# A change to a kernel

A Trainium2 kernel in raw Bass. Each change is traced through the code before it is run; then its result is given, and at the end why.

## The inputs

From the reference program:

~~~python
kernel_name = 'mk_hybrid_d1_jaxref_r4_0a09bd'
~~~

The reference program's inputs, by name, type and shape:

~~~text
L0_attn_a_sequence: float32 [1, 4096, 256]
L0_attn_a_A: float32 [256, 16]
L0_attn_a_W_B: float32 [16, 256]
L0_attn_a_b_B: float32 [16]
L0_attn_a_W_C: float32 [16, 256]
L0_attn_a_b_C: float32 [16]
L0_attn_a_W_Delta: float32 [1, 256]
L0_attn_a_b_Delta: float32 [1]
L0_attn_a_bias_Delta: float32 [1]
L0_attn_b_Wq: float32 [256, 256]
L0_attn_b_bq: float32 [256]
L0_attn_b_Wk: float32 [256, 256]
L0_attn_b_bk: float32 [256]
L0_attn_b_Wv: float32 [256, 256]
L0_attn_b_bv: float32 [256]
L0_attn_b_Wo: float32 [256, 256]
L0_attn_b_bo: float32 [256]
L0_ffn_theta: float32 [256, 256]
L0_ffn_phi: float32 [256, 256]
L0_ffn_theta_noise: float32 [256, 256]
L0_ffn_phi_noise: float32 [256, 256]
~~~

## The kernel

This version passes the check below. Parts that the changes do not touch are left out, as marked.

~~~python
from contextlib import ExitStack
import numpy as np
import concourse.bass as bass
from concourse import mybir
F32 = mybir.dt.float32
BF16 = mybir.dt.bfloat16
ACT = mybir.ActivationFunctionType
ALU = mybir.AluOpType
AXX = mybir.AxisListType.X
P = 128
S = 4096
D = 256
DH = D // P
NT = S // P
TPC = 4
CH = TPC * P
NC = S // CH
NS = 16
CPT = P // NS
# ... lines 20 to 24 left out
H = 16
DK = D // H
EPS = 1e-5
NPART = 3
Q_SLOTS = (0, 0, 0, 1, 1, 2)
# ... lines 30 to 59 left out
def make_sems(nc, ctx, stage, names):
    return [ctx.enter_context(nc.semaphore(f"{stage}_{n}")) for n in names.split()]
def looped(eng, n, body):
    with eng.Fori(0, n - 1) as i:
        body(i, True)
    body(n - 1, False)
def later(n):
    return not isinstance(n, int) or n > 0
def ends_apart(eng, n, body):
    body(0, True, False)
    with eng.Fori(1, n - 1) as i:
        body(i, False, False)
    body(n - 1, False, True)
# ... lines 73 to 79 left out
        last = nc.vector.bn_aggr(mem.mv[:, t, :], mem.six[:, t, :])
    last.then_inc(done, 1)
def norm_tiles(nc, mem, chunk, done):
    for k in range(TPC):
        t = chunk * TPC + k
        last = nc.vector.tensor_scalar(mem.xn[:, k, :], mem.x[:, t, :], mem.mv[:, t, 0:1],
                                       mem.rstd[:, t, 0:1], ALU.subtract, ALU.mult)
    last.then_inc(done, 1)
def transpose_chunk(nc, out, src, ident):
    for h in range(DH):
        for k in range(TPC):
            last = nc.tensor.transpose(out[:, h, k * P:(k + 1) * P], src[:, k, h * P:(h + 1) * P], ident[:])
    return last
def norm_and_project(nc, mem, io):
    with ExitStack() as ctx:
        def sb(name, shape, dt):
            return ctx.enter_context(nc.sbuf_tensor(name, shape, dt))
# ... lines 97 to 100 left out
        xnt = sb("np_xnt", [P, DH, CH], F32)
        rest = sb("np_rest", [P, DH, CH], F32)
        soft = sb("np_soft", [P, S], F32)
        std = sb("np_std", [P, NT, 1], F32)
        tp = ctx.enter_context(nc.psum_tensor("np_tp", [P, DH, CH], F32))
# ... lines 106 to 110 left out
        x_loaded = make_sems(nc, ctx, "np", "x0 x1 x2 x3")
        with nc.Block() as block:
# ... lines 113 to 146 left out
            def _(dve):
# ... lines 148 to 167 left out
                def chunk(i, more):
                    dve.wait_ge(t_ready, i + 1)
                    if more:
                        norm_tiles(nc, mem, i + 1, xn_ready)
                    dve.wait_ge(mid_ready, i + 1)
                    nc.vector.tensor_tensor(mem.xp[:, 2, :, bass.ts(i, CH)], rest[:], mem.xp[:, 1, :, bass.ts(i, CH)],
                                            ALU.subtract).then_inc(lo_ready, 1)
                    dve.wait_ge(proj_ready, i + 1)
                    for n, dst in enumerate((mem.b_rep, mem.c_rep, mem.delta)):
                        last = nc.vector.tensor_scalar(dst[:, bass.ts(i, CH)], pb[:, n, :], bias[:, n:n + 1], None,
                                                       ALU.add)
                    last.then_inc(proj_read, 1)
# ... lines 180 to 186 left out
            def _(act):
# ... lines 188 to 191 left out
                with act.Fori(0, NC) as i:
# ... lines 193 to 196 left out
                    nc.scalar.activation(mem.xp[:, 0, :, bass.ts(i, CH)], xnt[:], ACT.Copy).then_inc(hi_ready, 1)
                    act.wait_ge(rest_ready, i + 1)
                    nc.scalar.activation(mem.xp[:, 1, :, bass.ts(i, CH)], rest[:], ACT.Copy).then_inc(mid_ready, 1)
# ... lines 200 to 204 left out
            def _(pe):
                pe.wait_ge(consts, 1)
                pe.wait_ge(loaded, 48)
                pe.wait_ge(xn_ready, 1)
                transpose_chunk(nc, tp, mem.xn, mem.ident).then_inc(t_ready, 1)
                def chunk(i, more):
                    pe.wait_ge(xnt_ready, i + 1)
                    for n in range(3):
                        for h in range(DH):
                            last = nc.tensor.matmul(pb[:, n, :], w_bcd[:, h, n, :], xnt[:, h, :],
                                                    start=(h == 0), stop=(h == DH - 1))
                    last.then_inc(proj_ready, 1)
                    if more:
                        pe.wait_ge(xn_ready, i + 2)
                        pe.wait_ge(proj_read, i + 1)
                        transpose_chunk(nc, tp, mem.xn, mem.ident).then_inc(t_ready, 1)
                looped(pe, NC, chunk)
def selective_scan(nc, mem):
    with ExitStack() as ctx:
        def sb(name, shape, dt):
            return ctx.enter_context(nc.sbuf_tensor(name, shape, dt))
# ... lines 226 to 234 left out
        (xr_ready, w_done, decay_ready, u_done, scan_done, carry_saved, hc_done, y_done, y_copied, y_turned,
         x_added, act_passed, pool_passed) = make_sems(
            nc, ctx, "ss", "xr w decay u scan carry hc y ycopied yturned xadded actpassed poolpassed")
        with nc.Block() as block:
            @block.tensor
            def _(pe):
# ... lines 241 to 255 left out
                def chunk(c, first, last_chunk):
# ... lines 257 to 280 left out
            def _(act):
                act.sem_inc(scan_done, 2)
                act.sem_inc(y_turned, 1)
                def copy_y(k):
                    act.wait_ge(y_done, k * NJH + 2)
                    act.wait_ge(y_turned, k)
                    nc.scalar.activation(ysb[:], yb[:], ACT.Copy).then_inc(y_copied, 1)
                def chunk(c, first, last_chunk):
                    for j in range(NJ):
                        wait_apart(act, scan_done, c * NJ + j + 1, act_passed)
                        nc.scalar.activation(decay[:, j % 2, :], mem.delta[:, bass.ts(c, SC)], ACT.Exp,
                                             scale=mem.a_scale[:, j:j + 1]).then_inc(decay_ready, 1)
                        if j % NJH == 2 and not (first and j < NJH):
                            copy_y(c * DH + j // NJH)
# ... lines 295 to 297 left out
            def _(dve):
                dve.sem_inc(w_done, 2)
                dve.sem_inc(x_added, 1)
                def add_y(k, tile, half):
                    dve.wait_ge(y_turned, k + 1)
                    xs = mem.x[:, bass.ds(tile, TPS), half * P:(half + 1) * P]
                    nc.vector.tensor_tensor(xs, ty[:], xs, ALU.add).then_inc(x_added, 1)
                def times_b(c, j, n):
                    dve.wait_ge(xr_ready, n + 1)
                    nc.vector.tensor_tensor(w[:, j % 2, :], xr[:, j % 2, :], mem.b_rep[:, bass.ts(c, SC)],
                                            ALU.mult).then_inc(w_done, 1)
                def chunk(c, first, last_chunk):
                    for j in range(NJ):
# ... lines 311 to 313 left out
                        nc.vector.scalar_tensor_tensor(u[:, b, :], decay[:, b, :], -1.0, w[:, b, :], ALU.add,
                                                       ALU.mult).then_inc(u_done, 1)
# ... lines 316 to 322 left out
                        nc.vector.tensor_tensor_scan(st[:, b, :], decay[:, b, :], u[:, b, :], mem.carry[:, j:j + 1],
                                                     ALU.mult, ALU.add).then_inc(scan_done, 1)
# ... lines 325 to 333 left out
            def _(pool):
                pool.sem_inc(carry_saved, NJ)
                pool.sem_inc(hc_done, 2)
                pool.sem_inc(y_done, 2)
                def chunk(c, first, last_chunk):
                    for j in range(NJ):
                        n, b = c * NJ + j, j % 2
                        wait_apart(pool, scan_done, n + 3, pool_passed)
                        nc.gpsimd.tensor_copy(mem.carry[:, j:j + 1], st[:, b, SC - 1:SC]).then_inc(carry_saved, 1)
                        wait_apart(pool, y_done, n + 1, pool_passed)
                        nc.gpsimd.tensor_tensor(hc[:, b, :], st[:, b, :], mem.c_rep[:, bass.ts(c, SC)],
                                                ALU.mult).then_inc(hc_done, 1)
                ends_apart(pool, NSC, chunk)
def ffn_weights(nc, mem, io):
    with ExitStack() as ctx:
        def sb(name, shape, dt):
            return ctx.enter_context(nc.sbuf_tensor(name, shape, dt))
        ang = sb("angle", [P, DH, 2, D], F32)
        noise = sb("angle_noise", [P, DH, 2, D], F32)
        turns = sb("angle_turns", [P, DH, 2, D], F32)
        loaded, step, ready = make_sems(nc, ctx, "fw", "loaded step ready")
        with nc.Block() as block:
            @block.sync
            def _(sp):
                for n, (w, e) in enumerate(((io.theta, io.theta_noise), (io.phi, io.phi_noise))):
                    sp.dma_start(ang[:, :, n, :], w.rearrange("(h p) o -> p h o", p=P)).then_inc(loaded, 16)
                    sp.dma_start(noise[:, :, n, :], e.rearrange("(h p) o -> p h o", p=P)).then_inc(loaded, 16)
            @block.vector
            def _(dve):
                steps = Chain(dve, step)
                dve.wait_ge(loaded, 64)
# ... lines 365 to 372 left out
                nc.vector.tensor_scalar(ang[:], ang[:], PI_IN, -PI_IN, ALU.min, ALU.max).then_inc(ready, 1)
# ... lines 374 to 377 left out
def ffn(nc, mem, stage, out=None):
    with ExitStack() as ctx:
        def sb(name, shape):
            return ctx.enter_context(nc.sbuf_tensor(f"{stage}_{name}", shape, F32))
        UT = 2
        NU = NT // UT
        xn = sb("xn", [P, 2, UT, D])
        xnt = sb("xnt", [P, 2, DH, UT * P])
        sq = sb("sq", [P, 2, UT, 2, D])
        amp = sb("amp", [P, 2, UT, D])
        std = sb("std", [P, NT, 1])
        tp = ctx.enter_context(nc.psum_tensor(f"{stage}_tp", [P, 2, DH, UT * P], F32))
        ri = ctx.enter_context(nc.psum_tensor(f"{stage}_ri", [P, 2, UT, 2, D], F32))
        (std_ready, rstd_ready, xn_ready, t_ready, xnt_ready, ri_ready, sq_ready, sum_ready, amp_ready, x_ready,
         stats_done, stored, dve_passed) = make_sems(
            nc, ctx, stage, "std rstd xn t xnt ri sq sum amp x stats stored passed")
        with nc.Block() as block:
            @block.scalar
            def _(act):
                act.wait_ge(stats_done, 1)
                nc.scalar.activation(std[:], mem.mv[:, :, 1:2], ACT.Sqrt, bias=mem.eps[:, 0:1]).then_inc(std_ready, 1)
                def copy_turned(u, b):
                    act.wait_ge(t_ready, u + 1)
                    if later(u - 1):
                        act.wait_ge(ri_ready, u - 1)
                    nc.scalar.activation(xnt[:, b], tp[:, b], ACT.Copy).then_inc(xnt_ready, 1)
# ... lines 404 to 408 left out
                def pair(i, first, last_pair):
                    for b in range(2):
                        u = 2 * i + b
                        if not (last_pair and b == 1):
                            copy_turned(u + 1, 1 - b)
                        if not (first and b == 0):
                            roots(u - 1, 1 - b)
                        act.wait_ge(ri_ready, u + 1)
                        if later(u - 1):
                            act.wait_ge(amp_ready, u - 1)
                        nc.scalar.activation(sq[:, b], ri[:, b], ACT.Square).then_inc(sq_ready, 1)
# ... lines 420 to 423 left out
            def _(dve):
                def normalise(u, b):
                    if later(u - 1):
                        dve.wait_ge(t_ready, u - 1)
                    for k in range(UT):
                        t = u * UT + k
                        last = nc.vector.tensor_scalar(xn[:, b, k, :], mem.x[:, t, :], mem.mv[:, t, 0:1],
                                                       mem.rstd[:, t, 0:1], ALU.subtract, ALU.mult)
                    last.then_inc(xn_ready, 1)
                def add_amp(u, b):
                    dve.wait_ge(amp_ready, u + 1)
                    xs = mem.x[:, bass.ts(u, UT), :]
                    nc.vector.tensor_tensor(xs, xs, amp[:, b], ALU.add).then_inc(x_ready, 1)
                def stats(u):
# ... lines 438 to 441 left out
                def pair(i, first, last_pair):
                    for b in range(2):
                        u = 2 * i + b
                        if not last_pair:
                            normalise(u + 2, b)
                        if not (first and b == 0):
                            add_amp(u - 1, 1 - b)
                        dve.wait_ge(sq_ready, u + 1)
                        nc.vector.tensor_tensor(sq[:, b, :, 0, :], sq[:, b, :, 0, :], sq[:, b, :, 1, :],
                                                ALU.add).then_inc(sum_ready, 1)
                        if not (first and b == 0):
                            stats(u - 1)
                aggregate_stats(nc, mem, stats_done)
                dve.wait_ge(std_ready, 1)
                nc.vector.reciprocal(mem.rstd[:], std[:]).then_inc(rstd_ready, 1)
                dve.wait_ge(rstd_ready, 1)
# ... lines 458 to 463 left out
            def _(pe):
                def turn(u, b):
                    pe.wait_ge(xn_ready, u + 1)
                    if later(u - 1):
                        pe.wait_ge(xnt_ready, u - 1)
                    for h in range(DH):
                        for k in range(UT):
                            last = nc.tensor.transpose(tp[:, b, h, k * P:(k + 1) * P], xn[:, b, k, h * P:(h + 1) * P],
                                                       mem.ident[:])
                    last.then_inc(t_ready, 1)
                def pair(i, first, last_pair):
                    for b in range(2):
                        u = 2 * i + b
                        pe.wait_ge(xnt_ready, u + 1)
                        if later(u - 1):
                            pe.wait_ge(sq_ready, u - 1)
                        for k in range(UT):
                            for h in range(DH):
                                last = nc.tensor.matmul(ri[:, b, k, :, :], xnt[:, b, h, k * P:(k + 1) * P],
                                                        mem.w_ffn[:, h, :], start=(h == 0), stop=(h == DH - 1))
                        last.then_inc(ri_ready, 1)
                        if not last_pair:
                            turn(u + 2, b)
                turn(0, 0)
                turn(1, 1)
                ends_apart(pe, NU // 2, pair)
            if out is not None:
                @block.sync
                def _(sp):
                    ov = out.rearrange("a (t p) d -> (a p) t d", p=P)
                    with sp.Fori(0, NC) as i:
                        sp.wait_ge(x_ready, 2 * i + 2)
                        sp.dma_start(ov[:, bass.ts(i, TPC), :], mem.x[:, bass.ts(i, TPC), :]).then_inc(stored, 16)
                    sp.wait_ge(stored, 16 * NC)
def attention_project(nc, mem, io):
# ... lines 499 to 628 stand in the diff
            return ctx.enter_context(nc.sbuf_tensor(name, shape, dt))
        q_rows = sb("q_rows", [P, 2, S], BF16)
        k_rows = sb("k_rows", [P, 2, S], BF16)
        v_ones = sb("v_ones", [P, 2, NKT, VW], F32)
        prob = sb("prob", [P, PBUF, QH], F32)
        acc_sb = sb("acc_sb", [P, 2, CH], F32)
        part_max = sb("part_max", [P, QT, NC], F32)
        neg_max = sb("neg_max", [P, QT], F32)
        neg_rest = sb("neg_rest", [P, QT], F32)
        neg_parts = sb("neg_parts", [P, NPART, NT], BF16)
        max_rows = sb("max_rows", [NPART * NT, P], BF16)
        sc = ctx.enter_context(nc.psum_tensor("scores", [P, SB, CH], F32))
        acc = ctx.enter_context(nc.psum_tensor("acc", [P, CH], F32))
        mx = ctx.enter_context(nc.psum_tensor("max_scores", [P, 2, 2, CH], F32))
        (rows_loaded, ones_set, v_ready, max_ready, max_read, neg_ready, max_copied, max_moved, passed,
         s_ready, exp_done, pv_done, acc_read, split_step, stored0, stored1) = make_sems(
# ... lines 645 to 651 stand in the diff
            return (2 * h + half) * SLOTS + m + (1 if m >= TURN_AT else 0)
        def pair_bank(h, half, m):
            if isinstance(h, int) and (h, half) == (0, 0):
                return (m + 1) % 2
            return (half * SLOTS + m + (1 if m >= TURN_AT else 0)) % 2
        def turn_slot(h, half, last):
            return (2 * h + half + 1) * SLOTS + (0 if last else TURN_AT)
        def turned(half, last):
            bank = ((half + 1) * SLOTS + (0 if last else TURN_AT)) % 2
            return mx[:, bank, 0, :].bitcast(BF16)[0:NPART * NT, 0:P]
        def heads(eng, body):
            body(0, 0, True, False)
            with eng.Fori(0, (H - 2) // 2) as pair:
                body(2 * pair + 1, 1, False, False)
                body(2 * pair + 2, 0, False, False)
            body(H - 1, 1, False, True)
        with nc.Block() as block:
            @block.sync
            def _(sp):
# ... lines 671 to 678 stand in the diff
                        sp.dma_start(mem.att_t[bass.ds(h * DK, DK), half * QH + j * CH:half * QH + (j + 1) * CH],
                                     acc_sb[32 * j:32 * j + DK, half, :]).then_inc(stored[half], 16)
                    sp.dma_start(mem.sums[bass.ds(h * NC + half * 4, 4), :],
                                 acc_sb[DK:DK + 97:32, half, :]).then_inc(stored[half], 16)
                def move_max(h, half, par):
                    sp.wait_ge(max_copied, 2 * h + half + 1)
                    for n in range(NPART):
                        sp.dma_start(q_rows[KR + n:KR + n + 1, par, half * QH:(half + 1) * QH]
                                     .rearrange("o (t q) -> o t q", q=P),
                                     max_rows[n * NT + half * QT:n * NT + (half + 1) * QT, :]).then_inc(max_moved, 16)
                def head(h, par, first, last):
                    if not last:
                        if first:
                            sp.wait_ge(max_ready, 2)
                        else:
                            sp.wait_ge(s_ready, h * (4 * STEPS))
                        load(h + 1, 1 - par)
                    if not first:
                        store(h - 1, 1)
                    move_max(h, 1, par)
                    store(h, 0)
                    if not last:
                        move_max(h + 1, 0, 1 - par)
                load(0, 0)
                move_max(0, 0, 0)
                heads(sp, head)
                store(H - 1, 1)
                for s in stored:
                    sp.wait_ge(s, 16 * 5 * H)
            @block.gpsimd
            def _(pool):
# ... lines 710 to 715 left out
                def copy_v(h, par):
                    nc.gpsimd.tensor_copy(v_ones[:, par, :, 0:DK], mem.v[:, :, bass.ds(h * DK, DK)]).then_inc(v_ready, 1)
                copy_v(0, 0)
                copy_v(1, 1)
                with pool.Fori(0, (H - 2) // 2) as pair:
                    for par in range(2):
                        pool.wait_ge(pv_done, (2 * pair + par + 1) * STEPS)
                        copy_v(2 * pair + 2 + par, par)
            @block.tensor
            def _(pe):
                def max_unit(h, half, par, n):
                    t, c = n // NC, n % NC
                    if n == 0 and half == 0:
                        pe.wait_ge(rows_loaded, (h + 1) * LOAD)
# ... lines 730 to 755 left out
                def scores(h, par, t, j):
                    half, kt, n = t // NKT, t % NKT, 4 * t + j
                    if kt == 0 and j == 0:
                        pe.wait_ge(max_moved, (2 * h + half + 1) * 16 * NPART)
# ... lines 760 to 764 left out
                    nc.tensor.matmul(sc[:, n % SB, :], k_rows[0:KM, par, kt * P:(kt + 1) * P],
                                     q_rows[0:KM, par, q0:q0 + CH], start=True, stop=True).then_inc(s_ready, 1)
                def weigh(h, par, t):
                    half, kt = t // NKT, t % NKT
                    if t == 0:
                        pe.wait_ge(v_ready, h + 1)
# ... lines 771 to 792 left out
                pe.sem_inc(max_ready, 1)
# ... lines 794 to 805 left out
            def _(act):
                def copy_block(h, half):
                    act.wait_ge(pv_done, h * STEPS + (half + 1) * NKT)
                    if later(h):
                        act.wait_ge(stored[half], h * (16 * 5))
                    nc.scalar.activation(acc_sb[:, half, :], acc[:], ACT.Copy).then_inc(acc_read, 1)
# ... lines 812 to 827 left out
            def _(dve):
# ... lines 829 to 834 left out
                def split_max(h, half):
# ... lines 836 to 842 left out
                    nc.vector.tensor_tensor(neg_parts[:, 2, cols], neg_rest[:], neg_parts[:, 1, cols],
                                            ALU.subtract).then_inc(neg_ready, 1)
                def copy_turned(h, half, last=False):
                    if later(2 * h + half):
                        dve.wait_ge(max_moved, (2 * h + half) * (16 * NPART))
                    dve.wait_ge(max_ready, turn_slot(h, half, last) + 1)
                    copy = nc.vector.tensor_copy(max_rows[:], turned(half, last))
                    copy.then_inc(max_copied, 1)
                    dve.wait_ge(max_copied, 2 * h + half + 1)
                    dve.sem_inc(max_read, 1)
# ... lines 853 to 863 left out
                dve.sem_inc(max_read, 1)
# ... lines 865 to 871 left out
def attention_output(nc, mem, io):
    with ExitStack() as ctx:
        def sb(name, shape, dt):
            return ctx.enter_context(nc.sbuf_tensor(name, shape, dt))
# ... lines 876 to 884 left out
        (loaded, sums_loaded, one_hot, bias_added, recip_ready, rows_ready, att_ready, o_ready, x_ready,
         dve_passed) = make_sems(
            nc, ctx, "ao", "loaded sumsloaded onehot bias recip rows att o x passed")
        att_loaded = make_sems(nc, ctx, "ao", " ".join(f"att{i}" for i in range(NC)))
        with nc.Block() as block:
            @block.sync
            def _(sp):
                sp.dma_start(sums[:], mem.sums).then_inc(sums_loaded, 16)
                for i in range(NC):
                    sp.dma_start(att[:, :, i * CH:(i + 1) * CH],
                                 mem.att_t[:, i * CH:(i + 1) * CH].rearrange("(h p) t -> p h t", p=P)).then_inc(att_loaded[i], 16)
                    if i == 0:
                        sp.dma_start(w_o[:], io.w_o.rearrange("(h p) o -> p h o", p=P)).then_inc(loaded, 16)
                        sp.dma_start(b_o[:, 0, :], io.b_o).then_inc(loaded, 16)
            @block.gpsimd
            def _(pool):
# ... lines 901 to 906 left out
                pool.wait_ge(loaded, 32)
                with pool.Fori(0, NC) as i:
                    xs = mem.x[:, bass.ts(i, TPC), :]
                    nc.gpsimd.tensor_tensor(xs, xs, b_o[:].to_broadcast([P, TPC, D]), ALU.add).then_inc(bias_added, 1)
            @block.tensor
            def _(pe):
                def rows(i):
# ... lines 914 to 921 left out
                pe.wait_ge(loaded, 32)
# ... lines 923 to 934 left out
            def _(dve):
                def normalise(i):
                    dve.wait_ge(att_loaded[i], 16)
                    dve.wait_ge(rows_ready, i + 1)
                    if i >= 2:
                        dve.wait_ge(o_ready, i - 1)
                    nc.vector.tensor_tensor(att_n[:, i % 2], bc[:, i % 2], att[:, :, i * CH:(i + 1) * CH],
                                            ALU.mult).then_inc(att_ready, 1)
# ... lines 943 to 945 left out
                for i in range(NC):
                    if i < NC - 1:
                        normalise(i + 1)
                    dve.wait_ge(bias_added, i + 1)
                    dve.wait_ge(o_ready, i + 1)
                    xs = mem.x[:, i * TPC:(i + 1) * TPC, :]
                    nc.vector.tensor_tensor(xs, ob[:, i % 2], xs, ALU.add).then_inc(x_ready, 1)
                    dve.wait_ge(x_ready, i + 1)
                    for k in range(TPC):
                        layer_stats(nc, mem, i * TPC + k)
def hybrid_kernel(nc, io, out):
    with ExitStack() as ctx:
        def sb(name, shape, dt, where=ctx):
            return where.enter_context(nc.sbuf_tensor(name, shape, dt))
        mem = Mem()
        mem.x = sb("x_res", [P, NT, D], F32)
        mem.xn = sb("xn", [P, TPC, D], F32)
        mem.six = sb("bn_six", [P, NT, 6], F32)
        mem.mv = sb("mean_var", [P, NT, 2], F32)
        mem.rstd = sb("rstd", [P, NT, 1], F32)
        mem.ident = sb("ident", [P, P], F32)
        mem.ident_b = sb("ident_b", [P, P], BF16)
        mem.eps = sb("eps", [P, 1], F32)
        mem.w_ffn = sb("w_ffn", [P, DH, 2 * D], F32)
        with ExitStack() as scan:
            mem.xp = sb("x_parts", [P, NPART, DH, S], BF16, scan)
            mem.b_rep = sb("b_rep", [P, S], F32, scan)
            mem.c_rep = sb("c_rep", [P, S], F32, scan)
            mem.delta = sb("delta", [P, S], F32, scan)
            mem.a_scale = sb("a_scale", [P, NJ], F32, scan)
            mem.spread = sb("spread", [P, NJH, P], BF16, scan)
            mem.gather = sb("gather", [P, NJ, 32], F32, scan)
            mem.carry = sb("carry", [P, NJ], F32, scan)
            norm_and_project(nc, mem, io)
# ... lines 980 to 986 stand in the diff
        mem.att_t = nc.dram_tensor("att_t", [D, S], F32, kind="Internal").ap()
        mem.sums = nc.dram_tensor("att_sums", [H * NC, CH], F32, kind="Internal").ap()
        attention(nc, mem)
        attn.close()
        attention_output(nc, mem, io)
        ffn(nc, mem, "f2", out)
# ... lines 993 to 1007 stand in the diff
        "a_tiles": a["attn_a_A"].reshape(NJ, P).T,
        "w_bcd": np.stack([by_state(a["attn_a_W_B"]), by_state(a["attn_a_W_C"]),
                           np.tile(a["attn_a_W_Delta"].T, (1, P))], axis=1),
        "bias_bcd": np.stack([np.tile(a["attn_a_b_B"], CPT), np.tile(a["attn_a_b_C"], CPT),
# ... lines 1012 to 1019 stand in the diff
        "trig": rope_tables(),
    }
    nc = bacc.Bacc("TRN2", target_bir_lowering=False, num_devices=1)
    io = Mem()
    arrays = {f"in_{name}": np.ascontiguousarray(value) for name, value in arrays.items()}
    for name, value in arrays.items():
        io.__dict__[name.removeprefix("in_")] = nc.dram_tensor(name, value.shape, F32, kind="ExternalInput").ap()
    out = nc.dram_tensor("out", (1, S, D), F32, kind="ExternalOutput").ap()
    hybrid_kernel(nc, io, out)
    r = run_bass_kernel_spmd(nc, [arrays], core_ids=[0])
    return r.results[0]["out"]
~~~

## The check

Each version is built for the chip and then run in the instruction-level simulator with its race detector on. The run must end, and the outputs must be finite and agree with the reference within bounds. A version can fail by a data race, a semaphore race, a deadlock, NaN or inf, wrong values, a read of memory that it has not written, or a refusal by the build. The simulator fills memory that was never written with NaN and refuses most reads of bytes that still belong to an earlier tile.

## Change 1, to the kernel above

~~~diff
--- before.py
+++ after.py
@@ -499,130 +499,184 @@
     with ExitStack() as ctx:
         def sb(name, shape, dt):
             return ctx.enter_context(nc.sbuf_tensor(name, shape, dt))
-        w_qk = sb("w_qk", [P, 2, 2, DH, D], F32)
+        NU = 2 * DH
+        HP = P // 2
+        w_qk = sb("w_qk", [P, 2, DH, D], F32)
         b_qk = sb("b_qk", [P, 2, 2, DH], F32)
         w_v = sb("w_v", [P, DH, D], F32)
         b_v = sb("b_v", [P, D], F32)
         trig = sb("rope_trig", [P, 2, S], F32)
-        xnt = sb("ap_xnt", [P, DH, CH], F32)
+        xn = sb("ap_xn", [P, 2, TPC, D], F32)
+        xnt = sb("ap_xnt", [P, 2, DH, CH], F32)
         std = sb("ap_std", [P, NT, 1], F32)
-        term = sb("rope_terms", [P, 2, 2, CH], F32)
-        roped = sb("roped", [P, 2, CH], F32)
-        rest = sb("roped_rest", [P, 2, CH], F32)
-        parts = sb("roped_parts", [P, 2, NPART, CH], BF16)
+        swapped = sb("swapped", [P, NU, CH], F32)
+        term = sb("rope_terms", [P, NU, 2, CH], F32)
+        roped = sb("roped", [P, NU, CH], F32)
+        rest = sb("roped_rest", [P, NU, CH], F32)
+        parts = sb("roped_parts", [P, NU, NPART, CH], BF16)
         tp = ctx.enter_context(nc.psum_tensor("ap_tp", [P, DH, CH], F32))
         vb = ctx.enter_context(nc.psum_tensor("ap_v", [P, TPC, D], F32))
-        qb = ctx.enter_context(nc.psum_tensor("ap_qk", [P, 2, 2, CH], F32))
-        (loaded, trig_loaded, std_ready, rstd_ready, xn_ready, t_ready, xnt_ready, v_ready, v_read, qk_ready, terms,
-         roped_ready, hi_ready, rest_ready, mid_ready, lo_ready, stored0, stored1, stats_done) = make_sems(
-            nc, ctx, "ap", "loaded trig std rstd xn t xnt v vread qk terms roped hi rest mid lo stored0 stored1 stats")
-        stored = (stored0, stored1)
-        NU = 2 * DH
+        qb = ctx.enter_context(nc.psum_tensor("ap_qk", [P, NU, CH], F32))
+        (loaded, trig_loaded, std_ready, rstd_ready, xn_ready, t_ready, xnt_ready, v_ready, v_read, qk_ready,
+         swap_ready, terms, roped_ready, hi_ready, rest_ready, mid_ready, lo_ready, stats_done) = make_sems(
+            nc, ctx, "ap", "loaded trig std rstd xn t xnt v vread qk swap terms roped hi rest mid lo stats")
+        stored = make_sems(nc, ctx, "ap", "stored0 stored1 stored2 stored3")
         with nc.Block() as block:
             @block.sync
             def _(sp):
                 sp.dma_start(w_v[:], io.w_v.rearrange("(h p) o -> p h o", p=P)).then_inc(loaded, 16)
                 sp.dma_start(b_v[:], io.b_v).then_inc(loaded, 16)
                 for a in range(2):
-                    for r in range(2):
-                        sp.dma_start(w_qk[:, a, r], io.w_qk[a, r].rearrange("(h p) o -> p h o", p=P)).then_inc(loaded, 16)
+                    sp.dma_start(w_qk[:, a], io.w_qk[a].rearrange("(h p) o -> p h o", p=P)).then_inc(loaded, 16)
                 sp.dma_start(b_qk[:], io.b_qk).then_inc(loaded, 16)
                 sp.dma_start(trig[:], io.trig.rearrange("r p t -> p r t")).then_inc(trig_loaded, 16)
                 with sp.Fori(0, NC) as i:
                     for n in range(NU):
                         a, h = n // DH, n % DH
                         sp.wait_ge(lo_ready, i * NU + n + 1)
-                        sp.dma_start(mem.qk_parts[a, :, h * P:(h + 1) * P, bass.ts(i, CH)].rearrange("s p t -> p s t"),
-                                     parts[:, n % 2]).then_inc(stored[n % 2], 16)
+                        for s in range(2):
+                            sp.dma_start(
+                                mem.qk_parts[a, :, s, h * HP:(h + 1) * HP, bass.ts(i, CH)].rearrange("s p t -> p s t"),
+                                parts[s * HP:(s + 1) * HP, n]).then_inc(stored[n], 16)
                 for s in stored:
-                    sp.wait_ge(s, 16 * (NC * NU // 2 + 1))
+                    sp.wait_ge(s, 32 * NC)
             @block.scalar
             def _(act):
                 act.wait_ge(stats_done, 1)
                 nc.scalar.activation(std[:], mem.mv[:, :, 1:2], ACT.Sqrt, bias=mem.eps[:, 0:1]).then_inc(std_ready, 1)
-                act.sem_inc(v_read, 1)
-                act.sem_inc(stored0, 16)
-                act.sem_inc(stored1, 16)
-                with act.Fori(0, NC) as i:
+                def copy_turned(i, b):
                     act.wait_ge(t_ready, i + 1)
-                    nc.scalar.activation(xnt[:], tp[:], ACT.Copy).then_inc(xnt_ready, 1)
-                    for n in range(NU):
-                        g, b = i * NU + n, n % 2
-                        act.wait_ge(roped_ready, g + 1)
-                        act.wait_ge(stored[b], (i * DH + n // 2 + 1) * 16)
-                        nc.scalar.activation(parts[:, b, 0], roped[:, b], ACT.Copy).then_inc(hi_ready, 1)
-                        act.wait_ge(rest_ready, g + 1)
-                        nc.scalar.activation(parts[:, b, 1], rest[:, b], ACT.Copy).then_inc(mid_ready, 1)
+                    if later(i - 1):
+                        act.wait_ge(qk_ready, (i - 1) * NU)
+                    nc.scalar.activation(xnt[:, b], tp[:], ACT.Copy).then_inc(xnt_ready, 1)
+                def high(g, n):
+                    act.wait_ge(roped_ready, g + 1)
+                    if later(g - NU + 1):
+                        act.wait_ge(stored[n], (g - n) * (32 // NU))
+                    nc.scalar.activation(parts[:, n, 0], roped[:, n], ACT.Copy).then_inc(hi_ready, 1)
+                def middle(g, n):
+                    act.wait_ge(rest_ready, g + 1)
+                    nc.scalar.activation(parts[:, n, 1], rest[:, n], ACT.Copy).then_inc(mid_ready, 1)
+                def pair(p, first, last_pair):
+                    for b in range(2):
+                        i = 2 * p + b
+                        for n in range(NU):
+                            g = i * NU + n
+                            act.wait_ge(qk_ready, g + 1)
+                            if later(g - NU + 1):
+                                act.wait_ge(terms, g - NU + 1)
+                            nc.scalar.activation(swapped[0:HP, n], qb[HP:P, n], ACT.Copy)
+                            nc.scalar.activation(swapped[HP:P, n], qb[0:HP, n], ACT.Copy).then_inc(swap_ready, 1)
+                            if later(g):
+                                high(g - 1, (n - 1) % NU)
+                            if later(g - 1):
+                                middle(g - 2, (n - 2) % NU)
+                            if n == 1 and not (last_pair and b == 1):
+                                copy_turned(i + 1, 1 - b)
+                copy_turned(0, 0)
+                ends_apart(act, NC // 2, pair)
+                high(NC * NU - 1, NU - 1)
+                middle(NC * NU - 2, NU - 2)
+                middle(NC * NU - 1, NU - 1)
             @block.gpsimd
             def _(pool):
-                with pool.Fori(0, NC) as i:
+                def what_hi_leaves(g, n):
+                    pool.wait_ge(hi_ready, g + 1)
+                    if later(g - NU + 1):
+                        pool.wait_ge(lo_ready, g - NU + 1)
+                    nc.gpsimd.tensor_tensor(rest[:, n], roped[:, n], parts[:, n, 0],
+                                            ALU.subtract).then_inc(rest_ready, 1)
+                def chunk(i, first, last_chunk):
                     for n in range(NU):
-                        g, b = i * NU + n, n % 2
-                        pool.wait_ge(terms, g + 3)
-                        nc.gpsimd.tensor_tensor(roped[:, b], term[:, b, 0], term[:, b, 1], ALU.add).then_inc(roped_ready, 1)
-                        pool.wait_ge(hi_ready, g + 1)
-                        nc.gpsimd.tensor_tensor(rest[:, b], roped[:, b], parts[:, b, 0],
-                                                ALU.subtract).then_inc(rest_ready, 1)
+                        g = i * NU + n
+                        pool.wait_ge(terms, g + 1)
+                        if later(g - NU + 1):
+                            pool.wait_ge(rest_ready, g - NU + 1)
+                        nc.gpsimd.tensor_tensor(roped[:, n], term[:, n, 0], term[:, n, 1],
+                                                ALU.add).then_inc(roped_ready, 1)
+                        if later(g):
+                            what_hi_leaves(g - 1, (n - 1) % NU)
+                ends_apart(pool, NC, chunk)
+                what_hi_leaves(NC * NU - 1, NU - 1)
             @block.vector
             def _(dve):
-                dve.sem_inc(terms, 2)
+                def normalise(i, b):
+                    if later(i - 1):
+                        dve.wait_ge(t_ready, i - 1)
+                    for k in range(TPC):
+                        t = i * TPC + k
+                        last = nc.vector.tensor_scalar(xn[:, b, k, :], mem.x[:, t, :], mem.mv[:, t, 0:1],
+                                                       mem.rstd[:, t, 0:1], ALU.subtract, ALU.mult)
+                    last.then_inc(xn_ready, 1)
+                def low(g, n):
+                    dve.wait_ge(mid_ready, g + 1)
+                    nc.vector.tensor_tensor(parts[:, n, 2], rest[:, n], parts[:, n, 1], ALU.subtract).then_inc(lo_ready, 1)
+                def pair(p, first, last_pair):
+                    for b in range(2):
+                        i = 2 * p + b
+                        if not last_pair:
+                            normalise(i + 2, b)
+                        dve.wait_ge(v_ready, i + 1)
+                        for k in range(TPC):
+                            last = nc.vector.tensor_tensor(mem.v[:, i * TPC + k, :], vb[:, k, :], b_v[:], ALU.add)
+                        last.then_inc(v_read, 1)
+                        for n in range(NU):
+                            a, h, g = n // DH, n % DH, i * NU + n
+                            dve.wait_ge(qk_ready, g + 1)
+                            if later(g - NU + 1):
+                                dve.wait_ge(roped_ready, g - NU + 1)
+                            nc.vector.scalar_tensor_tensor(term[:, n, 0], qb[:, n], b_qk[:, 0, a, h:h + 1],
+                                                           trig[:, 0, bass.ts(i, CH)], ALU.add, ALU.mult)
+                            dve.wait_ge(swap_ready, g + 1)
+                            nc.vector.scalar_tensor_tensor(term[:, n, 1], swapped[:, n], b_qk[:, 1, a, h:h + 1],
+                                                           trig[:, 1, bass.ts(i, CH)], ALU.add,
+                                                           ALU.mult).then_inc(terms, 1)
+                            if later(g - 1):
+                                low(g - 2, (n - 2) % NU)
                 aggregate_stats(nc, mem, stats_done)
                 dve.wait_ge(std_ready, 1)
                 nc.vector.reciprocal(mem.rstd[:], std[:]).then_inc(rstd_ready, 1)
                 dve.wait_ge(rstd_ready, 1)
-                norm_tiles(nc, mem, 0, xn_ready)
-                dve.wait_ge(loaded, 112)
+                normalise(0, 0)
+                normalise(1, 1)
+                dve.wait_ge(loaded, 80)
                 dve.wait_ge(trig_loaded, 16)
-                def low(g, b):
-                    dve.wait_ge(mid_ready, g + 1)
-                    nc.vector.tensor_tensor(parts[:, b, 2], rest[:, b], parts[:, b, 1], ALU.subtract).then_inc(lo_ready, 1)
-                def chunk(i, more):
-                    if more:
-                        dve.wait_ge(t_ready, i + 1)
-                        norm_tiles(nc, mem, i + 1, xn_ready)
-                    dve.wait_ge(v_ready, i + 1)
-                    for k in range(TPC):
-                        last = nc.vector.tensor_tensor(mem.v[:, i * TPC + k, :], vb[:, k, :], b_v[:], ALU.add)
-                    last.then_inc(v_read, 1)
-                    for n in range(NU):
-                        a, h, g, b = n // DH, n % DH, i * NU + n, n % 2
-                        dve.wait_ge(qk_ready, g + 1)
-                        if n >= 2:
-                            dve.wait_ge(roped_ready, g - 1)
-                        for r in range(2):
-                            last = nc.vector.scalar_tensor_tensor(
-                                term[:, b, r], qb[:, b, r], b_qk[:, a, r, h:h + 1], trig[:, r, bass.ts(i, CH)],
-                                ALU.add, ALU.mult)
-                        last.then_inc(terms, 1)
-                        if n:
-                            low(g - 1, 1 - b)
-                    low(i * NU + NU - 1, (NU - 1) % 2)
-                looped(dve, NC, chunk)
+                ends_apart(dve, NC // 2, pair)
+                low(NC * NU - 2, NU - 2)
+                low(NC * NU - 1, NU - 1)
             @block.tensor
             def _(pe):
-                pe.wait_ge(xn_ready, 1)
-                transpose_chunk(nc, tp, mem.xn, mem.ident).then_inc(t_ready, 1)
-                pe.wait_ge(loaded, 112)
-                def chunk(i, more):
-                    pe.wait_ge(xnt_ready, i + 1)
-                    pe.wait_ge(v_read, i + 1)
-                    for k in range(TPC):
-                        for h in range(DH):
-                            last = nc.tensor.matmul(vb[:, k, :], xnt[:, h, k * P:(k + 1) * P], w_v[:, h, :],
-                                                    start=(h == 0), stop=(h == DH - 1))
-                    last.then_inc(v_ready, 1)
-                    for n in range(NU):
-                        a, half, b = n // DH, n % DH, n % 2
-                        pe.wait_ge(terms, i * NU + n + 1)
-                        for r in range(2):
+                def turn(i, b):
+                    pe.wait_ge(xn_ready, i + 1)
+                    for h in range(DH):
+                        for k in range(TPC):
+                            last = nc.tensor.transpose(tp[:, h, k * P:(k + 1) * P], xn[:, b, k, h * P:(h + 1) * P],
+                                                       mem.ident[:])
+                    last.then_inc(t_ready, 1)
+                def pair(p, first, last_pair):
+                    for b in range(2):
+                        i = 2 * p + b
+                        pe.wait_ge(xnt_ready, i + 1)
+                        if later(i):
+                            pe.wait_ge(v_read, i)
+                        for k in range(TPC):
                             for h in range(DH):
-                                last = nc.tensor.matmul(qb[:, b, r, :], w_qk[:, a, r, h, half * P:(half + 1) * P],
-                                                        xnt[:, h, :], start=(h == 0), stop=(h == DH - 1))
-                        last.then_inc(qk_ready, 1)
-                    if more:
-                        pe.wait_ge(xn_ready, i + 2)
-                        transpose_chunk(nc, tp, mem.xn, mem.ident).then_inc(t_ready, 1)
-                looped(pe, NC, chunk)
+                                last = nc.tensor.matmul(vb[:, k, :], xnt[:, b, h, k * P:(k + 1) * P], w_v[:, h, :],
+                                                        start=(h == 0), stop=(h == DH - 1))
+                        last.then_inc(v_ready, 1)
+                        for n in range(NU):
+                            a, half, g = n // DH, n % DH, i * NU + n
+                            if later(g - NU + 1):
+                                pe.wait_ge(terms, g - NU + 1)
+                            for h in range(DH):
+                                last = nc.tensor.matmul(qb[:, n, :], w_qk[:, a, h, half * P:(half + 1) * P],
+                                                        xnt[:, b, h, :], start=(h == 0), stop=(h == DH - 1))
+                            last.then_inc(qk_ready, 1)
+                            if n == 0 and not (last_pair and b == 1):
+                                turn(i + 1, 1 - b)
+                turn(0, 0)
+                pe.wait_ge(loaded, 80)
+                ends_apart(pe, NC // 2, pair)
 def attention(nc, mem):
     with ExitStack() as ctx:
         def sb(name, shape, dt):
@@ -645,7 +699,7 @@
             nc, ctx, "at", "rows ones v maxready maxread neg maxcopied maxmoved passed s exp pv accread "
             "split stored0 stored1")
         stored = (stored0, stored1)
-        LOAD = 16 * 2 * len(Q_SLOTS)
+        LOAD = 16 * 2 * 2 * len(Q_SLOTS)
         def pair_slot(h, half, m):
             if isinstance(h, int) and (h, half) == (0, 0):
                 return m + 1
@@ -671,8 +725,10 @@
                 def load(h, par):
                     for rows, which, slots in ((q_rows, 0, Q_SLOTS), (k_rows, 1, K_SLOTS)):
                         for n, part in enumerate(slots):
-                            sp.dma_start(rows[n * DK:(n + 1) * DK, par, :],
-                                         mem.qk_parts[which, part, bass.ds(h * DK, DK), :]).then_inc(rows_loaded, 16)
+                            for s in range(2):
+                                sp.dma_start(rows[n * DK + s * DK // 2:n * DK + (s + 1) * DK // 2, par, :],
+                                             mem.qk_parts[which, part, s, bass.ds(h * (DK // 2), DK // 2), :]
+                                             ).then_inc(rows_loaded, 16)
                 def store(h, half):
                     wait_apart(sp, acc_read, 2 * h + half + 1, passed)
                     for j in range(4):
@@ -980,7 +1036,7 @@
             selective_scan(nc, mem)
         ffn_weights(nc, mem, io)
         ffn(nc, mem, "f1")
-        mem.qk_parts = nc.dram_tensor("qk_parts", [2, NPART, D, S], BF16, kind="Internal").ap()
+        mem.qk_parts = nc.dram_tensor("qk_parts", [2, NPART, 2, D // 2, S], BF16, kind="Internal").ap()
         attn = ExitStack()
         mem.v = sb("v_all", [P, NKT, D], F32, attn)
         attention_project(nc, mem, io)
@@ -993,15 +1049,15 @@
 def rope_tables():
     freq = (1.0 / np.float32(10000.0) ** (np.arange(0, DK, 2, dtype=np.float32) / np.float32(DK))).astype(np.float32)
     ang = (np.arange(S, dtype=np.float32)[None, :] * freq[:, None]).astype(np.float32)
-    cos, sin = np.cos(ang), np.sin(ang)
-    return np.stack([np.tile(np.concatenate([cos, cos]), (P // DK, 1)),
-                     np.tile(np.concatenate([-sin, sin]), (P // DK, 1))]).astype(np.float32)
+    cos, sin = np.tile(np.cos(ang), (P // DK, 1)), np.tile(np.sin(ang), (P // DK, 1))
+    return np.stack([np.concatenate([cos, cos]), np.concatenate([-sin, sin])]).astype(np.float32)
 def kernel(**inputs):
     import concourse.bacc as bacc
     from concourse.bass_utils import run_bass_kernel_spmd
     a = {n.removeprefix("L0_"): np.asarray(v) for n, v in inputs.items()}
-    heads = lambda w: w.reshape(*w.shape[:-1], H, 2, DK // 2)
-    swap = lambda w: heads(w)[..., ::-1, :].reshape(w.shape)
+    halves = lambda w: w.reshape(*w.shape[:-1], DH, P // DK, 2, DK // 2).swapaxes(-3, -2)
+    by_halves = lambda w: halves(w).reshape(w.shape)
+    swap = lambda w: halves(w)[..., ::-1, :, :].reshape(w.shape)
     by_state = lambda w: np.tile(w.T, (1, CPT))
     arrays = {
         "x": a["attn_a_sequence"],
@@ -1012,8 +1068,8 @@
                               np.tile(a["attn_a_b_Delta"], P), np.tile(a["attn_a_bias_Delta"], P)], axis=1),
         "theta": a["ffn_theta"], "theta_noise": a["ffn_theta_noise"],
         "phi": a["ffn_phi"], "phi_noise": a["ffn_phi_noise"],
-        "w_qk": np.stack([np.stack([w, swap(w)]) for w in (a["attn_b_Wq"], a["attn_b_Wk"])]),
-        "b_qk": np.stack([np.stack([b, swap(b)]) for b in (a["attn_b_bq"], a["attn_b_bk"])])
+        "w_qk": np.stack([by_halves(w) for w in (a["attn_b_Wq"], a["attn_b_Wk"])]),
+        "b_qk": np.stack([np.stack([order(b) for b in (a["attn_b_bq"], a["attn_b_bk"])]) for order in (by_halves, swap)])
         .reshape(2, 2, DH, P).transpose(3, 0, 1, 2),
         "w_v": a["attn_b_Wv"], "b_v": np.tile(a["attn_b_bv"], (P, 1)),
         "w_o": a["attn_b_Wo"], "b_o": np.tile(a["attn_b_bo"], (P, 1)),
~~~

### Trace

1. Hunks in order.
- attention_project buffers: `w_qk` loses its swapped copy. `xn` and `xnt` get two slots. `swapped` is new, and `term`, `roped`, `rest`, `parts` get NU=4 slots. `qb` becomes [P, 4, CH].
- Semaphores: `swap_ready` is new and `stored` grows from two to four; every pre-increment is gone.
- sp: two 64-partition stores per unit, and the final wait is 32*NC.
- act: `copy_turned`, `high`, `middle` and two partition-crossing copies.
- pool: `roped`, with `rest` one unit behind.
- dve: `normalise` two chunks ahead, term 0 from `qb`, term 1 from `swapped`, `low` two units behind.
- pe: `turn` after unit 0, and one projection per unit.
- attention: `LOAD` doubles, and each row load is split over s.
- DRAM `qk_parts` is [2, 3, 2, 128, S].
- Host: new column order, bias order and trig order.

2. Space. The stage holds w_qk 4096, w_v 2048, b_v 1024, trig 32768, xn 8192, xnt 8192, swapped 8192, term 16384, roped 8192, rest 8192, parts 12288, small 160: 109728 bytes. The residents (x 32768, v_all 32768, xn 4096, w_ffn 4096, small about 1.9K) add about 75.7K. The total, near 185K, is well below the roughly 208 KiB the Trainium skill gives as usable. PSUM: tp 2 banks, vb 2, qb 4, exactly 8 as before.

3. Is the layout consistent? `halves` gives (DH, 2, 8, 8), so output row s*64 + head*8 + d within each half of 128. `swap` reverses axis -3, which is s. Exchanging partitions 0-63 with 64-127 therefore yields the rotary partner. `b_qk` is stacked order first, then a, and becomes [P, order, a, h]; the reads `b_qk[:, 0, a, h:h + 1]` and `b_qk[:, 1, a, h:h + 1]` match. Trig: 8 frequencies tiled 8 times make 64 rows, concatenated to 128, with -sin on s=0. The arithmetic is x1·cos − x2·sin and x2·cos + x1·sin.

4. DRAM and reload. A store writes rows h*64..h*64+63 of half s from `parts[s * HP:(s + 1) * HP, n]`, shape [64, 3, 512] on both sides. Head 9 sits in half 1, local head 1: row 64+8=72 = 9*8, which is `h * (DK // 2)`. The destination for n=2, s=1 is rows 40..47, since `s * DK // 2` is 8. Per load there are 2 tables × 6 slots × 2 = 24 DMAs, 384 increments, equal to the new `LOAD`. This takes K_SLOTS as length 6, which the old constant already implied. The layout holds.

5. Load counts: w_v, b_v, two w_qk and b_qk are five DMAs, so 80 is right. Trig has its own 16.

6. First trips. DVE runs `normalise(0, 0)` and `normalise(1, 1)` with no wait, since later(-1) and later(0) are false. PE runs turn(0,0) on xn_ready 1. ACT copy_turned(0,0) needs t_ready 1 and gives xnt_ready 1. PE chunk 0: v matmuls, then qk units 0..3 without a terms wait (later(-3..0) false). After n=0 it runs turn(1,1): xn_ready 2 is met, and tp is free because xnt_ready 1 was waited. DVE normalise(2,0) waits t_ready 1, so xn slot 0 has been read.

7. Does the three-engine pipeline stall? At unit g, DVE needs qk_ready g+1, roped_ready g-3 and swap_ready g+1. ACT gives swap g after finishing step g-1, which holds high(g-2) and middle(g-3); those need terms up to g-1, already given. Next ACT high(g-1) needs roped g-1, from pool on terms g. Pool then does what_hi_leaves(g-2) on hi_ready g-1, given in ACT step g-1, and lo_ready g-5, given in DVE step g-4. ACT middle(g-2) follows, and DVE low(g-2) is released. No backward edge appears.

8. Does the chunk edge stall? ACT at i, n=1 waits t_ready i+2, which PE issues after unit 0 of chunk i; that needs xn_ready i+2, produced by DVE at chunk i-1 or in the prologue. PE chunk i+1 needs v_read i+1, given by DVE before chunk i's units. At the end, i=7 skips both turn and copy (`last_pair and b == 1`). Chunk 6 still turns 7, normalised at i=5. Tail: high(31) releases what_hi_leaves(31); middle(30) uses rest 30 from pool step 31; low(30) and low(31) follow. lo_ready reaches 32 = 8*4. No deadlock.

9. Reuse of slots, tested at g=8, n=0.
- qb[0]: PE waits terms 5, so DVE finished term 1 of unit 4, itself after swap_ready 5. Both of ACT's reads and DVE's read are done, as ACT is strict FIFO and the increment rides the second copy.
- swapped[0]: ACT waits terms 5.
- term[0]: DVE waits roped_ready 5.
- roped[0]: pool waits rest_ready 5, and that rest had waited hi_ready 5, so ACT's read is over too.
- rest[0]: lo_ready 5 covers low(4), which followed middle(4).
- parts[0]: high(8) waits stored[0] ≥ 8*8 = 64 = two chunks × 32. Middle and low follow behind it.

10. Is the shared `stored[n]` a semaphore race? Two DMAs add 16 each. When ACT waits for 32i, chunk i's stores cannot be issued, since they need lo_ready of that chunk. The wait needs every increment outstanding, so no partial fill can pass it. The final 32*8=256 is exact.

11. xnt reuse: copy_turned(2,0) in chunk 1 waits qk_ready 4, the end of chunk 0. The earlier v matmuls come before those in PE order, so both readers are closed. vb for chunk i waits v_read i. In the loop, p=1 begins at g=8, so `later` returning true for expressions never waits on an invalid early unit.

12. Operand legality. The ACT copies read qb partitions 64-127 into 0-63 and the reverse, 64 lanes with quadrant-aligned starts; the Trainium skill states no rule against crossing partitions on ScalarE. DVE term 1 has SBUF inputs all starting at partition 0, so no quadrant mismatch. Pool touches SBUF only. Term 0 has one PSUM tensor.

13. One real suspicion: after qk_ready g+1, ACT reads bank qb[:, n] while DVE reads the same bank for term 0, with no order between them. The Trainium skill's PSUM page says two engines reading one bank × quadrant at once raise PSUM_COLLISION on silicon. No line orders these reads. The bytes are only read, so in the ordinary sense there is no memory race; the check is the simulator's race detector, and whether it counts two reads is not shown. Every pair involving a write is ordered by step 9.

14. Attention: `load` keeps its gate, and PE waits (h+1)*384; the last value is 6144. The consumers in lines 730 to 764 are partly left out, but the printed waits scale through `LOAD`.

15. Weighing: layout, counts, reuse and progress all close. The riskiest access is the pair of reads of `qb[:, n]`; against the following write it is closed by `pe.wait_ge(terms, g - NU + 1)` through `swap_ready`, but read against read stays open. The expectation is a pass, with a PSUM bank conflict as the main alternative.

Verdict before the run: it passes the check (chance of passing: 72 in 100).

### Result

The version failed with a data race.

~~~text
PsumBankConflict: PSUM bank conflict (core 0): DVE READ(ap_qk) and the earlier Activation READ(ap_qk) both use PSUM bank 4, partitions 0-31, and nothing orders them: the earlier instruction is Activation instruction #217 and engine DVE is only synchronized with Activation instructions through #215.
Prior Instruction I-4357 : ACT Activation out=[dt.float32@swapped_set+131072:[[2048, 64], [1, 512]]] in=[dt.float32@ap_qk_set:[[2048, 64], [1, 512]], 0, 1, 0] func=ActivationFunctionType.Copy  update:S[ap_swap]++1
Current Instruction I-4786 : DVE TensorScalarPtr wait:S[ap_qk]>=1 out=[dt.float32@rope_terms_set:[[4096, 128], [1, 512]]] in=[dt.float32@ap_qk_set:[[2048, 128], [1, 512]], dt.float32@b_qk_set:[[8, 128], [1, 1]], dt.float32@rope_trig_set:[[8192, 128], [1, 512]]] op0=AluOpType.add reverse0=False op1=AluOpType.mult reverse1=False apply_transpose=False is_tensor_scalar_addr=False is_scalar_tensor_tensor=True is_tensor_tensor_scan=False negate_second_output=False 
~~~

## Trying a fix

Step 13 found this: on bank 4, Activation #217, the `swapped` copy of `ap_qk`, and DVE's term 0 run after the same `ap_qk` count, with DVE synchronized only through #215. The repair must put the existing `swap_ready` wait before DVE's first read.

~~~diff
--- before.py
+++ after.py
@@ -624,9 +624,9 @@
                             a, h, g = n // DH, n % DH, i * NU + n
                             dve.wait_ge(qk_ready, g + 1)
+                            dve.wait_ge(swap_ready, g + 1)
                             if later(g - NU + 1):
                                 dve.wait_ge(roped_ready, g - NU + 1)
                             nc.vector.scalar_tensor_tensor(term[:, n, 0], qb[:, n], b_qk[:, 0, a, h:h + 1],
                                                            trig[:, 0, bass.ts(i, CH)], ALU.add, ALU.mult)
-                            dve.wait_ge(swap_ready, g + 1)
                             nc.vector.scalar_tensor_tensor(term[:, n, 1], swapped[:, n], b_qk[:, 1, a, h:h + 1],
                                                            trig[:, 1, bass.ts(i, CH)], ALU.add,
~~~

The increment of `swap_ready` rides ACT's second copy, so both ACT reads of `qb[:, n]` end before either DVE read, and `terms` still guards the next PE write. ACT's copy for unit g needs only terms of earlier units, so the moved wait closes no cycle. No count or space changes. What remains is a fault hidden behind the first stop, in the partition-crossing copies, the split reload or left-out lines. Chance of passing: 85 in 100.

The patched version passed the check.

The run confirms that, with the `swap_ready` wait before term 0, the check finds no conflict or stall; the patched version was not run on a chip. The patch cures the fault and gives up the overlap of DVE's term 0 with ACT's copies of that unit. The kept `qk_ready` wait is now redundant, since `swap_ready` follows it. "needs only terms of earlier units" is false: ACT's copies also wait on `qk_ready` at g + 1. That count needs no term of unit g, so the moved wait still closes no cycle. "Either DVE read" is also wrong: DVE reads `qb[:, n]` once a unit, in term 0, and term 1 reads `swapped`.

## Why change 1 failed

Two engines may not access one PSUM bank and 32-partition quadrant at once, reads against reads included. The rule is in the message and on the Trainium skill's PSUM page. Before the change only DVE read `qb` in the printed blocks of this stage. By that page a chip would be harmed when the accesses overlap: `PSUM_COLLISION`, status 1004, and mostly wrong data for the readers (not run).

The trace in hindsight. Step 13 found the exact pair and cited the right rule, then set it aside with "The bytes are only read, so in the ordinary sense there is no memory race". It left open whether the check counts two reads. The PSUM page says "reads against reads included", so the pair was already a hazard, whatever the detector counted. The unordered pair stands in the first unit and in every later one, which called for a forecast of failure.

Step 15 repeated the error by leaving the pair open and still forecasting a pass.

Step 9 is right that `swap_ready` through `terms` protects `qb` against the next matmul, but that orders only the later write. Step 7 listed `qk_ready` and `swap_ready` together as DVE's needs at unit g, which hid that DVE's `qb` read comes between the two waits. Its finding that the pipeline does not stall also holds in the patched version, where both waits come before that read.

To carry over. When a change gives a second engine a read of a PSUM tensor, check that a semaphore orders it against every other engine's access to that bank and quadrant, reads included. A common wait on the matmul's semaphore releases both readers and orders neither.
